# A change to a kernel

A Trainium2 kernel in Tile for eight cores. Each change is traced through the code before it is run; then its result is given, and at the end why.

## The inputs

From the reference program:

~~~python
kernel_name = 'mk_adaln_d1_jaxref_r8_544310'
~~~

The reference program's inputs, by name, type and shape, before any split over the cores:

~~~text
L0_attn_hidden_states: bfloat16 [8, 512, 128]
L0_attn_ln1_g: bfloat16 [128]
L0_attn_ln1_b: bfloat16 [128]
L0_attn_ln2_g: bfloat16 [128]
L0_attn_ln2_b: bfloat16 [128]
L0_attn_q_U: bfloat16 [128, 16, 48]
L0_attn_q_V: bfloat16 [16, 48, 8]
L0_attn_q_b: bfloat16 [16, 8]
L0_attn_k_U: bfloat16 [128, 16, 48]
L0_attn_k_V: bfloat16 [16, 48, 8]
L0_attn_k_b: bfloat16 [16, 8]
L0_attn_v_U: bfloat16 [128, 16, 48]
L0_attn_v_V: bfloat16 [16, 48, 8]
L0_attn_v_b: bfloat16 [16, 8]
L0_attn_out_U: bfloat16 [128, 96]
L0_attn_out_V: bfloat16 [96, 128]
L0_attn_out_b: bfloat16 [128]
L0_attn_fc1_U: bfloat16 [128, 64]
L0_attn_fc1_V: bfloat16 [64, 512]
L0_attn_fc1_b: bfloat16 [512]
L0_attn_fc2_U: bfloat16 [512, 64]
L0_attn_fc2_V: bfloat16 [64, 128]
L0_attn_fc2_b: bfloat16 [128]
L0_ffn_norm_weight: bfloat16 [128]
L0_ffn_router_w: bfloat16 [8, 128]
L0_ffn_sw1: bfloat16 [128, 512]
L0_ffn_sb1: bfloat16 [512]
L0_ffn_sw2: bfloat16 [512, 128]
L0_ffn_sb2: bfloat16 [128]
L0_ffn_ew1: bfloat16 [8, 128, 512]
L0_ffn_eb1: bfloat16 [8, 512]
L0_ffn_ew2: bfloat16 [8, 512, 128]
L0_ffn_eb2: bfloat16 [8, 128]
L0_c: bfloat16 [8, 128]
L0_wmod: bfloat16 [128, 768]
~~~

## The kernel

This version passes the check below.

~~~python
import contextlib
from concourse import mybir, bass
F = mybir.dt.float32
B = mybir.dt.bfloat16
R = mybir.dt.float32r
I32 = mybir.dt.int32
A = mybir.ActivationFunctionType
OP = mybir.AluOpType
AX = mybir.AxisListType
CORES = ("core_a", "core_b", "hbm")
NEG = -1.0e30
P = 128
NT = 4
def input_shard_spec():
    return {
        "L0_attn_hidden_states": (CORES, None, None),
        "L0_c": (CORES, None),
    }
def kernel(tc, ins, outs):
    nc = tc.nc
    g = lambda n: ins["L0_" + n]
    with (
        tc.sbuf_pool(name="per", bufs=1) as per,
        tc.sbuf_pool(name="wk", bufs=2) as wk,
        contextlib.ExitStack() as stack,
    ):
        ps0 = tc.psum_pool(name="ps0", bufs=2)
        ps = ps0.__enter__()
        dma = [nc.sync, nc.scalar, nc.gpsimd]
        def T(shape, dt, name):
            return per.tile(shape, dt, name=name)
        ccol = T([P, 1], B, "ccol")
        nc.scalar.dma_start(out=ccol[:], in_=g("c").rearrange("a p -> p a"))
        wmod = T([P, 768], B, "wmod")
        nc.scalar.dma_start(out=wmod[:], in_=g("wmod")[:, :])
        nc.scalar.preload_act_table_set("natural_log_exp_and_others")
        x_bf = T([P, NT, P], B, "x_bf")
        nc.sync.dma_start(out=x_bf[:], in_=g("attn_hidden_states")[0].rearrange("(n p) d -> p n d", p=P))
        U = {}
        V = {}
        for w in "kqv":
            U[w] = T([P, 768], B, "U" + w)
            V[w] = T([P, 6, 8], B, "V" + w)
        ldU = lambda w, e: e.dma_start(out=U[w][:], in_=g("attn_%s_U" % w).rearrange("d h r -> d (h r)"))
        ldV = lambda w, e: e.dma_start(out=V[w][:], in_=g("attn_%s_V" % w).rearrange("h r e -> (h r) e").rearrange("(p j) e -> p j e", j=6))
        ldU("k", nc.sync)
        ldV("k", nc.sync)
        ldU("q", nc.sync)
        ldV("q", nc.sync)
        prmA = T([4, P], B, "prmA")
        for r0, nm in ((0, "attn_k_b"), (1, "attn_q_b")):
            nc.sync.dma_start(out=prmA[r0:r0 + 1, :], in_=g(nm)[:, :].rearrange("h e -> (h e)").rearrange("(a p) -> a p", p=P))
        nc.sync.dma_start(out=prmA[2:3, :], in_=g("attn_ln1_g").rearrange("(a p) -> a p", p=P))
        nc.sync.dma_start(out=prmA[3:4, :], in_=g("attn_ln1_b").rearrange("(a p) -> a p", p=P))
        ldU("v", nc.sync)
        ldV("v", nc.sync)
        outU = T([P, 96], B, "outU")
        nc.sync.dma_start(out=outU[:], in_=g("attn_out_U")[:, :])
        outV = T([96, P], B, "outV")
        nc.sync.dma_start(out=outV[:], in_=g("attn_out_V")[:, :])
        prm = T([64, P], B, "prm")
        r = 0
        rows = {}
        for nm, n in (("attn_v_b", 1), ("attn_ln2_g", 1), ("attn_ln2_b", 1), ("attn_fc1_b", 4), ("ffn_norm_weight", 1),
                      ("ffn_sb1", 4), ("ffn_eb1", 32), ("ffn_router_w", 8)):
            ap = g(nm)
            src = ap[:, :] if len(ap.shape) == 2 else ap
            if len(ap.shape) == 1:
                src = ap.rearrange("(a p) -> a p", p=P)
            elif nm == "ffn_eb1":
                src = ap.rearrange("e (c p) -> (e c) p", p=P)
            elif nm == "attn_v_b":
                src = ap[:, :].rearrange("h e -> (h e)").rearrange("(a p) -> a p", p=P)
            nc.sync.dma_start(out=prm[r:r + n, :], in_=src)
            rows[nm] = r
            r += n
        nrows = r
        brow = T([1, 2, P], B, "brow")
        nc.sync.dma_start(out=brow[:, 0, :], in_=g("attn_out_b").rearrange("(a p) -> a p", a=1))
        nc.sync.dma_start(out=brow[:, 1, :], in_=g("attn_fc2_b").rearrange("(a p) -> a p", a=1))
        f1U = T([P, 64], B, "f1U")
        nc.sync.dma_start(out=f1U[:], in_=g("attn_fc1_U")[:, :])
        f1V = T([64, 512], B, "f1V")
        nc.sync.dma_start(out=f1V[:], in_=g("attn_fc1_V")[:, :])
        f2U = T([P, 4, 64], B, "f2U")
        nc.sync.dma_start(out=f2U[:], in_=g("attn_fc2_U").rearrange("(c p) r -> p c r", p=P))
        f2V = T([64, P], B, "f2V")
        nc.sync.dma_start(out=f2V[:], in_=g("attn_fc2_V")[:, :])
        eb2 = T([9, P], B, "eb2")
        nc.sync.dma_start(out=eb2[0:8, :], in_=g("ffn_eb2")[:, :])
        nc.sync.dma_start(out=eb2[8:9, :], in_=g("ffn_sb2").rearrange("(a p) -> a p", a=1))
        w1 = T([P, 9, 512], B, "w1")
        w2 = T([P, 9, 4, P], B, "w2")
        onesb = T([P, P], B, "onesb")
        nc.vector.memset(onesb[:], 1.0)
        zer = T([P, 512], B, "zer")
        nc.vector.memset(zer[:], 0.0)
        ident = T([P, P], B, "ident")
        nc.gpsimd.affine_select(out=ident[:], in_=onesb[:], compare_op=OP.is_equal, fill=0.0, base=0,
                                pattern=[[-1, P]], channel_multiplier=1)
        hm0 = T([P, 16], B, "hm0")
        hmask = T([P, 16], B, "hmask")
        nc.gpsimd.affine_select(out=hm0[:], in_=onesb[:, 0:16], compare_op=OP.is_ge, fill=0.0, base=0,
                                pattern=[[-8, 16]], channel_multiplier=1)
        nc.gpsimd.affine_select(out=hmask[:], in_=hm0[:], compare_op=OP.is_ge, fill=0.0, base=7,
                                pattern=[[8, 16]], channel_multiplier=-1)
        mA = T([P, P], B, "mA")
        nc.gpsimd.affine_select(out=mA[:], in_=zer[:, 0:P], compare_op=OP.is_ge, fill=NEG, base=0,
                                pattern=[[-1, P]], channel_multiplier=1)
        epsc = T([P, 1], F, "epsc")
        nc.vector.memset(epsc[:], 1e-5)
        kmask = T([P, 4], F, "kmask")
        nc.vector.tensor_reduce(kmask[:], hmask[:].rearrange("p (j hh) -> p hh j", j=4), axis=AX.X, op=OP.add)
        identR = T([P, P], R, "identR")
        nc.vector.tensor_copy(identR[:], ident[:])
        Va = T([P, NT, 16, 9], B, "Va")
        comb = T([P, NT, 8], F, "comb")
        cbb = T([P, NT, 9], B, "cbb")
        nhalf = T([P, 4], F, "nhalf")
        st = {}
        def act_rsqrt(out, var, n, tag):
            lv = wk.tile([P, n], F, name="lv" + tag)
            nc.scalar.activation(lv[:], var, A.Ln, bias=epsc[:])
            st["exp"] = nc.scalar.activation(out, lv[:], A.Exp, scale=-0.5)
        def pool_rsqrt(out, var, eps, n, tag):
            v = wk.tile([P, n], F, name="prs" + tag)
            nc.gpsimd.tensor_scalar(v[:], var, eps, None, op0=OP.add)
            return nc.gpsimd.tensor_tensor(out, v[:], nhalf[:, 0:n], op=OP.pow)
        ca = wk.tile([P, 1], F, name="ca")
        nc.vector.scalar_tensor_tensor(ca[:], ccol[:], -1.0, ccol[:], op0=OP.mult, op1=OP.max)
        ce = wk.tile([P, 1], F, name="ce")
        nc.scalar.activation(ce[:], ca[:], A.Exp, scale=-1.0)
        cn = wk.tile([P, 1], F, name="cn")
        nc.vector.scalar_tensor_tensor(cn[:], ccol[:], 0.0, ce[:], op0=OP.is_ge, op1=OP.max)
        cd = wk.tile([P, 1], F, name="cd")
        nc.vector.tensor_scalar(cd[:], ce[:], 1.0, None, op0=OP.add)
        nc.vector.tensor_mul(cn[:], cn[:], ccol[:])
        nc.vector.reciprocal(cd[:], cd[:])
        nc.vector.tensor_mul(cn[:], cn[:], cd[:])
        csil = T([P, P], B, "csil")
        nc.vector.tensor_scalar(csil[:], onesb[:], cn[:], None, op0=OP.mult)
        mod = T([P, 6, P], F, "mod")
        warm_ps = ps.tile([P, 512], F, name="dmy", bufs=1)
        def warm(n):
            for _ in range(n):
                nc.tensor.matmul(warm_ps[:], lhsT=onesb[:], rhs=zer[:], start=True, stop=True)
        pe_pro = tc.manual_schedule(engines={mybir.EngineType.PE})
        pe_pro.__enter__()
        warm(5)
        ups = {}
        def fold_t(w):
            ups[w] = ps.tile([P, 768], B, name="ex")
            for j in range(6):
                nc.tensor.transpose(ups[w][:, j * P:(j + 1) * P], U[w][:].rearrange("d (p j) -> d j p", j=6)[:, j, :], ident[:])
        fold_t("k")
        mps = ps.tile([P, 512], F, name="acc")
        nc.tensor.matmul(mps[:, 0:256], lhsT=csil[:], rhs=wmod[:, 0:256], start=True, stop=True)
        fold_t("q")
        warm(3)
        scA = T([P, P], F, "scA")
        nc.vector.tensor_scalar(scA[:], mps[:, P:2 * P], 1.0, None, op0=OP.add)
        nc.scalar.copy(mod[:, 0, :], mps[:, 0:P])
        def stats(src_of, n, tag):
            st = wk.tile([P, n, 6], F, name="st" + tag)
            mv = wk.tile([P, n, 2], F, name="mv" + tag)
            for i in range(n):
                nc.vector.bn_stats(st[:, i, :], src_of(i))
            for i in range(n):
                nc.vector.bn_aggr(mv[:, i, :], st[:, i, :])
            return mv
        bc = lambda t, n=NT: t.unsqueeze(1).to_broadcast([P, n, P])
        mv = stats(lambda i: x_bf[:, i, :], NT, "x")
        rs = wk.tile([P, NT], F, name="rsx")
        act_rsqrt(rs[:], mv[:, :, 1], NT, "x")
        h = T([P, NT, P], F, "h")
        xn = T([P, NT, P], F, "xn")
        n1 = T([P, NT, P], R, "n1")
        for i in range(NT):
            nc.vector.scalar_tensor_tensor(xn[:, i, :], x_bf[:, i, :], mv[:, i, 0:1], scA[:], op0=OP.subtract, op1=OP.mult)
        for i in range(NT):
            nc.vector.scalar_tensor_tensor(h[:, i, :], xn[:, i, :], rs[:, i:i + 1], mod[:, 0, :], op0=OP.mult, op1=OP.add)
        mv = stats(lambda i: h[:, i, :], NT, "h")
        rs = wk.tile([P, NT], F, name="rsh")
        act_rsqrt(rs[:], mv[:, :, 1], NT, "h")
        nmr = wk.tile([P, NT], F, name="nmrh")
        nc.vector.scalar_tensor_tensor(nmr[:], mv[:, :, 0], -1.0, rs[:], op0=OP.mult, op1=OP.mult)
        for i in range(NT):
            if i % 2:
                nc.scalar.activation(n1[:, i, :], h[:, i, :], A.Identity, bias=nmr[:, i:i + 1], scale=rs[:, i:i + 1])
            else:
                nc.vector.tensor_scalar(n1[:, i, :], h[:, i, :], mv[:, i, 0:1], rs[:, i:i + 1], op0=OP.subtract, op1=OP.mult)
        h_dram = nc.dram_tensor("h_rows", [512, P], F, kind="Internal")
        nc.sync.dma_start(out=h_dram[:, :].rearrange("(n p) d -> p n d", p=P), in_=h[:])
        hp = T([P, NT, P], F, "hp")
        xp = T([P, NT, P], B, "xp")
        ISQ = 1.0 / (8.0 ** 0.5)
        Wfv = T([P, P], R, "Wfv")
        vbd = {}
        Wf = {}
        for w in "kqv":
            vbd[w] = T([P, 6, 16, 8], B, "vbd" + w)
            nc.gpsimd.tensor_tensor(vbd[w][:], V[w][:].unsqueeze(2).to_broadcast([P, 6, 16, 8]),
                                    hmask[:].unsqueeze(1).unsqueeze(3).to_broadcast([P, 6, 16, 8]), op=OP.mult)
        nc.gpsimd.memset(Va[:, :, :, 8:9], 1.0)
        nc.gpsimd.memset(cbb[:], 1.0)
        nc.gpsimd.memset(nhalf[:], -0.5)
        def fold(w):
            vb = vbd[w]
            ut = T([P, 768], B, "ut" + w)
            nc.scalar.copy(ut[:], ups[w][:])
            wps = ps.tile([P, 512], F, name="mx")
            for j in range(6):
                nc.tensor.matmul(wps[:, 0:P], lhsT=ut[:, j * P:(j + 1) * P], rhs=vb[:, j, :, :].rearrange("p h e -> p (h e)"),
                                 start=(j == 0), stop=(j == 5))
            Wf[w] = Wfv if w == "v" else T([P, P], R, "Wf" + w)
            nc.scalar.activation(Wf[w][:], wps[:, 0:P], A.Copy, scale=ISQ if w == "q" else 1.0)
        fold("k")
        fold("q")
        cpa = ps.tile([P, 512], B, name="pv", bufs=1)
        nc.tensor.transpose(cpa[:, 0:4], prmA[:], ident[0:4, 0:4])
        colA = T([P, 4], F, "colA")
        nc.vector.tensor_copy(colA[:], cpa[:, 0:4])
        qbs = T([P, 1], F, "qbs")
        nc.vector.tensor_scalar(qbs[:], colA[:, 1:2], ISQ, None, op0=OP.mult)
        kbm = T([P, 4], F, "kbm")
        nc.vector.tensor_scalar(kbm[:], kmask[:], colA[:, 0:1], None, op0=OP.mult)
        warm(6)
        fold_t("v")
        x1T = T([P, 512], R, "x1T")
        xps = [ps.tile([P, 512], F, name="acc") for _ in range(2)]
        for i in (2, 3, 0, 1):
            nc.tensor.matmul(xps[i // 2][:, (i % 2) * P:(i % 2 + 1) * P], lhsT=n1[:, i, :], rhs=identR[:], start=True, stop=True)
        nc.vector.tensor_scalar(x1T[:, 256:512], xps[1][:, 0:256], colA[:, 2:3], colA[:, 3:4], op0=OP.mult, op1=OP.add)
        nc.scalar.activation(x1T[:, 0:256], xps[0][:, 0:256], A.Identity, bias=colA[:, 3:4], scale=colA[:, 2:3])
        warm(2)
        fold("v")
        warm(1)
        pe_pro.__exit__(None, None, None)
        ps0.__exit__(None, None, None)
        psA = stack.enter_context(tc.psum_pool(name="psA", bufs=1, reuse_waits="tile"))
        psB_cm = tc.psum_pool(name="psB", bufs=1, reuse_waits="tile")
        psB = psB_cm.__enter__()
        def ext(dt=F, w=512):
            return psA.tile([P, w], dt, name="oth", bufs=1)
        def sct():
            return psB.tile([P, 2, 512], F, name="sc", bufs=3)
        QT = T([P, 512], R, "QT")
        KT = T([P, 4, 512], R, "KT")
        kps = sct()
        nc.tensor.matmul(kps[:, 0, :], lhsT=Wf["k"][:], rhs=x1T[:], start=True, stop=True)
        qps = sct()
        nc.tensor.matmul(qps[:, 0, :], lhsT=Wf["q"][:], rhs=x1T[:], start=True, stop=True)
        nc.scalar.activation(KT[:, 0, :], kps[:, 0, :], A.Identity, bias=kbm[:, 0:1], scale=kmask[:, 0:1])
        nc.vector.tensor_scalar(QT[:, 256:512], qps[:, 0, 256:512], qbs[:], None, op0=OP.add)
        KF = T([P, 512], F, "KF")
        nc.vector.tensor_scalar(KF[:], kps[:, 0, :], colA[:, 0:1], None, op0=OP.add)
        for hh in range(1, 4):
            nc.gpsimd.tensor_scalar(KT[:, hh, :], KF[:], kmask[:, hh:hh + 1], None, op0=OP.mult)
        nc.gpsimd.dma_start(out=w1[:, 8, :], in_=g("ffn_sw1")[:, :])
        nc.gpsimd.dma_start(out=w2[:, 8, :, :], in_=g("ffn_sw2").rearrange("(c p) o -> p c o", p=P))
        for e2 in range(4):
            nc.gpsimd.dma_start(out=w1[:, 2 * e2:2 * e2 + 2, :], in_=g("ffn_ew1")[2 * e2:2 * e2 + 2].rearrange("e d h -> d e h"))
            nc.gpsimd.dma_start(out=w2[:, 2 * e2:2 * e2 + 2, :, :], in_=g("ffn_ew2")[2 * e2:2 * e2 + 2].rearrange("e (c p) o -> p e c o", p=P))
        nc.gpsimd.dma_start(out=hp[:].rearrange("p (g o) d -> p g o d", o=2), in_=h_dram[:, :].rearrange("(g p o) d -> p g o d", g=2, o=2))
        nc.gpsimd.dma_start(out=xp[:].rearrange("p (g o) d -> p g o d", o=2), in_=g("attn_hidden_states")[0].rearrange("(g p o) d -> p g o d", g=2, o=2))
        nc.vector.tensor_scalar(QT[:, 0:256], qps[:, 0, 0:256], qbs[:], None, op0=OP.add)
        def make_v():
            vps = ext()
            for i in range(NT):
                nc.tensor.matmul(vps[:, i * P:(i + 1) * P], lhsT=x1T[:, i * P:(i + 1) * P], rhs=Wfv[:], start=True, stop=True)
            nc.vector.tensor_copy(Va[:, :, :, 0:8], vps[:].rearrange("p (n h e) -> p n h e", n=NT, h=16))
        col = T([P, 64], F, "col")
        rw = T([P, 8], B, "rw")
        C = lambda nm, k=0: col[:, rows[nm] + k:rows[nm] + k + 1]
        def columns():
            cps = ext(B, 1024)
            nc.tensor.transpose(cps[:, 0:nrows], prm[0:nrows, :], ident[0:nrows, 0:nrows])
            nc.vector.tensor_copy(col[:, 0:nrows], cps[:, 0:nrows])
            nc.gpsimd.tensor_copy(rw[:], col[:, rows["ffn_router_w"]:rows["ffn_router_w"] + 8])
            vbb = st["vbb"] = T([P, P], B, "vbb")
            nc.gpsimd.tensor_scalar(vbb[:], onesb[:], C("attn_v_b"), 1.0, op0=OP.mult, op1=OP.mult)
        ouT = T([96, P], B, "ouT")
        fT = T([64, 5, P], B, "fT")
        Wo = T([P, P], B, "Wo")
        F1 = T([P, 512], B, "F1")
        F2 = T([P, 4, P], B, "F2")
        brows = T([P, 2, P], F, "brows")
        hb = T([P, NT, P], F, "hb")
        def ffold1():
            tps = ext(B, 1024)
            nc.tensor.transpose(tps[0:96, 0:P], outU[:], ident[:])
            nc.tensor.transpose(tps[0:64, P:2 * P], f1U[:], ident[:])
            for cki in range(4):
                nc.tensor.transpose(tps[0:64, (2 + cki) * P:(3 + cki) * P], f2U[:, cki, :], ident[:])
            nc.vector.tensor_copy(ouT[:], tps[0:96, 0:P])
            nc.vector.tensor_copy(fT[:], tps[0:64, P:6 * P].rearrange("p (a b) -> p a b", b=P))
        def ffold2():
            wps = ext()
            nc.tensor.matmul(wps[:, 0:P], lhsT=ouT[:], rhs=outV[:], start=True, stop=True)
            nc.vector.tensor_copy(Wo[:], wps[:, 0:P])
        def ffold3():
            wps = ext()
            nc.tensor.matmul(wps[:], lhsT=fT[:, 0, :], rhs=f1V[:], start=True, stop=True)
            nc.vector.tensor_copy(F1[:], wps[:])
        def ffold4():
            wps = ext()
            for cki in range(4):
                nc.tensor.matmul(wps[:, cki * P:(cki + 1) * P], lhsT=fT[:, 1 + cki, :], rhs=f2V[:], start=True, stop=True)
            nc.vector.tensor_mul(F2[:], wps[:].rearrange("p (a b) -> p a b", b=P), bc(gate["a"][:]))
        scB = T([P, P], F, "scB")
        xg = T([P, NT, P], F, "xg")
        def scale_w2():
            for e in (8, 0, 1, 2, 3, 4, 5, 6, 7):
                nc.gpsimd.tensor_mul(w2[:, e, :, :], w2[:, e, :, :], bc(gate["b"][:]))
                if e == 8:
                    nc.gpsimd.tensor_mul(eb2[:], eb2[:], gate["b"][0:9, :])
        gate = {}
        def mod_rest():
            mp2 = ext()
            nc.tensor.matmul(mp2[:], lhsT=csil[:], rhs=wmod[:, 256:768], start=True, stop=True)
            nc.vector.tensor_copy(mod[:, 2:6, :], mp2[:].rearrange("p (a b) -> p a b", b=P))
            for nm, i in (("a", 2), ("b", 5)):
                s = T([P, P], F, "gs" + nm)
                nc.gpsimd.tensor_scalar(s[:], mod[:, i, :], 0.0, 2.0, op0=OP.is_ge, op1=OP.mult)
                nc.gpsimd.tensor_scalar(s[:], s[:], -1.0, 1.0, op0=OP.add, op1=OP.mult)
                gt = T([P, P], F, "gate" + nm)
                nc.gpsimd.tensor_mul(gt[:], s[:], mod[:, i, :])
                nc.gpsimd.tensor_scalar(gt[:], gt[:], 0.25, 1.0, op0=OP.max, op1=OP.mult)
                nc.gpsimd.tensor_mul(gt[:], gt[:], s[:])
                gate[nm] = gt
            nc.gpsimd.tensor_scalar(scB[:], mod[:, 4, :], 1.0, 1.0, op0=OP.add, op1=OP.mult)
        def ffold5():
            bps = ext()
            nc.tensor.matmul(bps[:, 0:P], lhsT=st["vbb"][:], rhs=Wo[:], start=True, stop=False, skip_group_check=True)
            nc.tensor.matmul(bps[:, 0:P], lhsT=onesb[0:1, :], rhs=brow[:, 0, :], start=False, stop=True, skip_group_check=True)
            nc.tensor.matmul(bps[:, P:2 * P], lhsT=onesb[0:1, :], rhs=brow[:, 1, :], start=True, stop=True, skip_group_check=True)
            nc.vector.tensor_copy(brows[:], bps[:, 0:2 * P].rearrange("p (a b) -> p a b", b=P))
            nc.gpsimd.tensor_add(hb[:], hp[:], bc(brows[:, 0, :]))
            t = T([P, P], F, "gfb")
            nc.gpsimd.tensor_mul(t[:], gate["a"][:], brows[:, 1, :])
            nc.gpsimd.tensor_add(xg[:], xp[:], bc(t[:]))
        rj = lambda j: slice(32 * j, 32 * j + 32)
        units = [(3, jp, (hh,)) for hh in range(4) for jp in range(2)]
        units += [(2, jp, (hh,)) for hh in range(4) for jp in range(2)]
        units += [(1, jp, (2 * x, 2 * x + 1)) for x in range(2) for jp in range(2)]
        units += [(0, jp, (0, 1, 2, 3)) for jp in range(2)]
        pTs = {}
        pvt = {}
        def pvtile(G):
            st["pv"] = psA.tile([P, 512], F, name="pv", bufs=1)
            pvt[G] = st["pv"][:, 0:288].rearrange("p (a h e) -> p a h e", a=2, e=9)
        def warm2(n):
            for _ in range(n):
                nc.tensor.matmul(st["pv"][:, 288:512], lhsT=onesb[:], rhs=zer[:, 0:224], start=True, stop=True, skip_group_check=True)
        pvtile(0)
        def front(u):
            s, jp, hhs = units[u]
            W = (s + 1) * P
            n = len(hhs)
            sc = sct()
            for k, hh in enumerate(hhs):
                for b in range(2):
                    j = 2 * jp + b
                    nc.tensor.matmul(sc[:, b, k * W:(k + 1) * W], lhsT=QT[rj(j), s * P:(s + 1) * P], rhs=KT[rj(j), hh, 0:W],
                                     start=(k == 0), stop=False, skip_group_check=True)
            for k in range(n):
                for b in range(2):
                    nc.tensor.matmul(sc[:, b, (k + 1) * W - P:(k + 1) * W], lhsT=ident[:], rhs=mA[:], start=False, stop=True, skip_group_check=True)
            small = u == len(units) - 1
            nm = wk.tile([P, 2, n], B if small else F, name="nm%d" % n, bufs=4)
            nc.vector.tensor_reduce(nm[:], sc[:, :, 0:n * W].rearrange("p b (k w) -> p b k w", w=W), axis=AX.X, op=OP.max, negate=True)
            def finish():
                ex = wk.tile([P, 2, n, W], B, name="ex%d" % (n * W), bufs=4)
                if small:
                    for b in range(2):
                        nc.tensor.matmul(sc[:, b, :].rearrange("p (k w) -> p k w", w=W), lhsT=ident[:],
                                         rhs=nm[:, b, :].unsqueeze(2).to_broadcast([P, n, W]), start=False, stop=True, skip_group_check=True)
                    st["exp"] = nc.scalar.activation(ex[:].rearrange("p b n w -> p b (n w)"), sc[:], A.Exp)
                else:
                    for b in range(2):
                        for k in range(n):
                            st["exp"] = nc.scalar.activation(ex[:, b, k, :], sc[:, b, k * W:(k + 1) * W], A.Exp, bias=nm[:, b, k:k + 1])
                pT = wk.tile([P, 2, n, s + 1, P], B, name="pT%d" % (n * W), bufs=6)
                nc.sync.dma_start_transpose(out=pT[:].rearrange("p b n k q -> p (b n k) q"), in_=ex[:].rearrange("p b n w -> p (b n w)"))
                pTs[u] = pT
            return finish
        def back(u):
            s, jp, hhs = units[u]
            G = 0 if s >= 2 else 1
            if G not in pvt:
                pvtile(G)
            pT = pTs.pop(u)
            for b in range(2):
                for k, hh in enumerate(hhs):
                    hd = 4 * (2 * jp + b) + hh
                    for kt in range(s + 1):
                        nc.tensor.matmul(pvt[G][:, s % 2, hd, :], lhsT=pT[:, b, k, kt, :], rhs=Va[:, kt, hd, :],
                                         start=(kt == 0), stop=(kt == s), skip_group_check=True)
        def normalise(G):
            ctx = T([P, 2, 16, 8], B, "ctx%d" % G)
            rd = wk.tile([P, 2, 16], F, name="rd")
            nc.vector.reciprocal(rd[:], pvt[G][:, :, :, 8])
            nc.vector.tensor_mul(ctx[:], pvt[G][:, :, :, 0:8], rd[:].unsqueeze(3).to_broadcast([P, 2, 16, 8]))
            return ctx
        G1, G2 = (2, 2), (0, 2)
        fillers = [None, make_v, None, mod_rest, None, columns, None, ffold1, None, ffold2, None, ffold3, None, ffold4, None, ffold5, scale_w2]
        xm = T([P, NT, P], F, "xm")
        x2T = T([P, 512], B, "x2T")
        nT = T([P, 512], B, "nT")
        cbT = T([9, 512], B, "cbT")
        nosync = mybir.DependencyInfo(mybir.DependencyClass.NoSync, mybir.DependencyReason.DATA)
        def mid(G, ctx, oth):
            t0, n = G
            N = n * P
            sl = slice(t0 * P, t0 * P + N)
            tg = slice(t0, t0 + n)
            v2 = lambda t: t.rearrange("p (a b) -> p a b", b=P)
            cp = oth(B, 1024)
            for o in range(n):
                nc.tensor.transpose(cp[:, o * P:(o + 1) * P], ctx[:, o, :, :].rearrange("p h e -> p (h e)"), ident[:])
            cT = wk.tile([P, N], B, name="cT")
            nc.vector.tensor_copy(cT[:], cp[:, 0:N])
            yield
            ap = oth()
            for o in range(n):
                nc.tensor.matmul(ap[:, o * P:(o + 1) * P], lhsT=cT[:, o::2], rhs=Wo[:], start=True, stop=True)
            h2 = wk.tile([P, n, P], F, name="h2")
            nc.vector.tensor_add(h2[:], v2(ap[:, 0:N]), hb[:, tg, :])
            if t0 == 0:
                yield
            mv2 = stats(lambda o: h2[:, o, :], n, "m")
            rs2 = wk.tile([P, n], F, name="rs2")
            if t0 == 2:
                act_rsqrt(rs2[:], mv2[:, :, 1], n, "m")
                po = None
            else:
                po = pool_rsqrt(rs2[:], mv2[:, :, 1], 1e-5, n, "a")
            xh = wk.tile([P, n, P], F, name="xh")
            xi = nc.gpsimd.tensor_mul(xh[:], h2[:], bc(gate["a"][:], n))
            if po:
                tc.add_manual_dep(xi.ins, po.ins.name, nosync, reason="the root first")
            nc.gpsimd.tensor_add(xh[:], xh[:], xg[:, tg, :])
            yield
            n2 = wk.tile([P, n, P], B, name="n2")
            for o in range(n):
                nc.vector.tensor_scalar(n2[:, o, :], h2[:, o, :], mv2[:, o, 0:1], rs2[:, o:o + 1], op0=OP.subtract, op1=OP.mult)
            tp = oth(B, 1024)
            for o in range(n):
                nc.tensor.transpose(tp[:, o * P:(o + 1) * P], n2[:, o, :], ident[:])
            nc.vector.tensor_scalar(x2T[:, sl], tp[:, 0:N], C("attn_ln2_g"), C("attn_ln2_b"), op0=OP.mult, op1=OP.add)
            yield
            gl = wk.tile([P, 4, N], B, name="gl")
            for c2 in range(2):
                hp = psC.tile([P, 512], F, name="ha", bufs=3)
                for c in (2 * c2, 2 * c2 + 1):
                    o = (c % 2) * N
                    nc.tensor.matmul(hp[:, o:o + N], lhsT=F1[:, c * P:(c + 1) * P], rhs=x2T[:, sl], start=True, stop=True)
                for c in (2 * c2, 2 * c2 + 1):
                    o = (c % 2) * N
                    gi = nc.scalar.activation(gl[:, c, :], hp[:, o:o + N], A.Gelu_apprx_tanh, bias=C("attn_fc1_b", c))
                    tc.add_manual_dep(gi.ins, st["exp"].ins.name, nosync, reason="one table load")
            yield
            mp = oth()
            for c in range(4):
                for o in range(n):
                    nc.tensor.matmul(mp[:, o * P:(o + 1) * P], lhsT=gl[:, c, o * P:(o + 1) * P], rhs=F2[:, c, :], start=(c == 0 and o == 0), stop=(c == 3),
                                     skip_group_check=True)
            nc.vector.tensor_add(xm[:, tg, :], v2(mp[:, 0:N]), xh[:])
            mv3 = stats(lambda o: xm[:, t0 + o, :], n, "m")
            rs3 = wk.tile([P, n], F, name="rs3")
            pool_rsqrt(rs3[:], mv3[:, :, 1], 1e-5, n, "b")
            h3 = wk.tile([P, n, P], F, name="h3")
            for o in range(n):
                nc.vector.scalar_tensor_tensor(h3[:, o, :], xm[:, t0 + o, :], mv3[:, o, 0:1], scB[:], op0=OP.subtract, op1=OP.mult)
            yield
            for o in range(n):
                nc.vector.scalar_tensor_tensor(h3[:, o, :], h3[:, o, :], rs3[:, o:o + 1], mod[:, 3, :], op0=OP.mult, op1=OP.add)
            sq = wk.tile([P, P], F, name="sq")
            ms = wk.tile([P, n], F, name="ms")
            for o in range(n):
                nc.vector.tensor_tensor_reduce(sq[:], h3[:, o, :], h3[:, o, :], 1.0 / 128.0, 1e-8, OP.mult, OP.add, ms[:, o:o + 1])
            rr = wk.tile([P, n], F, name="rr")
            nc.gpsimd.tensor_tensor(rr[:], ms[:], nhalf[:, 0:n], op=OP.pow)
            yield
            nn = wk.tile([P, n, P], B, name="nn")
            for o in range(n):
                nc.vector.tensor_scalar(nn[:, o, :], h3[:, o, :], rr[:, o:o + 1], None, op0=OP.mult)
            tp = oth(B, 1024)
            for o in range(n):
                nc.tensor.transpose(tp[:, o * P:(o + 1) * P], nn[:, o, :], ident[:])
            nc.vector.tensor_scalar(nT[:, sl], tp[:, 0:N], C("ffn_norm_weight"), None, op0=OP.mult)
            yield
            lp = oth()
            for o in range(n):
                nc.tensor.matmul(lp[:, o * 8:o * 8 + 8], lhsT=nT[:, (t0 + o) * P:(t0 + o + 1) * P], rhs=rw[:], start=True, stop=True)
            pr = wk.tile([P, n, 8], F, name="pr")
            nc.scalar.activation(pr[:], lp[:, 0:n * 8].rearrange("p (a b) -> p a b", b=8), A.Tanh, scale=0.5)
            yield
            nc.vector.tensor_scalar(pr[:], pr[:], 0.5, 0.5, op0=OP.mult, op1=OP.add)
            m8 = wk.tile([P, n, 8], F, name="m8")
            pm = wk.tile([P, n, 8], F, name="pm")
            for o in range(n):
                nc.vector.max(m8[:, o, :], pr[:, o, :])
            for o in range(n):
                nc.vector.scalar_tensor_tensor(pm[:, o, :], pr[:, o, :], m8[:, o, 1:2], pr[:, o, :], op0=OP.is_ge, op1=OP.mult)
            dn = wk.tile([P, n], F, name="dn")
            nc.vector.tensor_reduce(dn[:], pm[:], axis=AX.X, op=OP.add)
            nc.vector.tensor_scalar(dn[:], dn[:], 1e-6, None, op0=OP.add)
            nc.vector.reciprocal(dn[:], dn[:])
            nc.vector.tensor_mul(cbb[:, tg, 0:8], pm[:], dn[:].unsqueeze(2).to_broadcast([P, n, 8]))
            nc.vector.tensor_mul(comb[:, tg, :], pm[:], dn[:].unsqueeze(2).to_broadcast([P, n, 8]))
            yield
            tp = oth(B, 1024)
            for o in range(n):
                nc.tensor.transpose(tp[0:9, o * P:(o + 1) * P], cbb[:, t0 + o, :], ident[:])
            nc.vector.tensor_copy(cbT[:, sl], tp[0:9, 0:N])
            yield
        acc = T([P, NT, P], F, "moeacc")
        mine = T([P, NT, P], B, "mine")
        seen = set()
        split = ((8, 2), (8, 0), (1, 0), (3, 0))
        def hidden(e, t0, n):
            N = n * P
            hs = wk.tile([P, 4, 512], B, name="hs", bufs=4)
            bias = lambda c: C("ffn_sb1", c) if e == 8 else C("ffn_eb1", e * 4 + c)
            per_bank = 512 // N
            def step(c0):
                if n == 4:
                    act = c0 != 1
                else:
                    act = c0 == 0 or (e, t0) not in split
                hp = psC.tile([P, 512], F, name="ha" if act else "hd", bufs=3 if act else 1)
                for c in range(c0, c0 + per_bank):
                    o = (c - c0) * N
                    nc.tensor.matmul(hp[:, o:o + N], lhsT=w1[:, e, c * P:(c + 1) * P], rhs=nT[:, t0 * P:t0 * P + N], start=True, stop=True)
                for c in range(c0, c0 + per_bank):
                    o = (c - c0) * N
                    if act:
                        nc.scalar.activation(hs[:, c, 0:N], hp[:, o:o + N], A.Relu, bias=bias(c))
                    else:
                        nc.vector.tensor_scalar(hs[:, c, 0:N], hp[:, o:o + N], bias(c), 0.0, op0=OP.add, op1=OP.max)
            return hs, [lambda c0=c0: step(c0) for c0 in range(0, 4, per_bank)]
        todo = []
        def output(e, t0, n, hs, last=()):
            box = []
            def step(o):
                if not box:
                    box.append(psC.tile([P, 512], F, name="acc", bufs=2))
                op_ = box[0][:, o * P:(o + 1) * P]
                t = t0 + o
                for c in range(4):
                    nc.tensor.matmul(op_, lhsT=hs[:, c, o * P:(o + 1) * P], rhs=w2[:, e, c, :], start=(c == 0), stop=(c == 3 and e != 8))
                if e == 8:
                    nc.tensor.matmul(op_, lhsT=cbT[:, t * P:(t + 1) * P], rhs=eb2[:], start=False, stop=True)
                if o == n - 1:
                    todo.append(combine)
            def combine():
                if e == 8:
                    sl = slice(t0, t0 + n)
                    nc.vector.tensor_add(acc[:, sl, :], box[0][:, 0:n * P].rearrange("p (a b) -> p a b", b=P), (acc if t0 in seen else xm)[:, sl, :])
                else:
                    for k in range(n):
                        t = t0 + k
                        nc.vector.scalar_tensor_tensor((mine if t in last else acc)[:, t, :], box[0][:, k * P:(k + 1) * P], comb[:, t, e:e + 1],
                                                       (acc if t in seen else xm)[:, t, :], op0=OP.mult, op1=OP.add)
                seen.update(range(t0, t0 + n))
            return [lambda o=o: step(o) for o in range(n)]
        def weave(a, b):
            steps = [((i + 0.5) / len(a), 0, f) for i, f in enumerate(a)] + [((i + 0.5) / len(b), 1, f) for i, f in enumerate(b)]
            for _, _, f in sorted(steps, key=lambda x: x[:2]):
                f()
        def warm3(n):
            if n:
                w = psC.tile([P, 512], F, name="hd", bufs=1)
                for _ in range(n):
                    nc.tensor.matmul(w[:], lhsT=onesb[:], rhs=zer[:], start=True, stop=True)
        with tc.manual_schedule(engines={mybir.EngineType.PE}):
            pend = {}
            backs = list(range(16))
            hook = {}
            for u in range(len(units) + 1):
                if u < len(units):
                    pend[u] = front(u)
                if u - 1 in pend:
                    pend.pop(u - 1)()
                want = u - 5 if u < 17 else {17: 14, 18: 16}.get(u, 16)
                while backs and backs[0] < want:
                    back(backs.pop(0))
                if u == 18:
                    ctx1 = normalise(0)
                    m1 = mid(G1, ctx1, ext)
                if u in (19, 20):
                    next(m1)
                warm2(0)
                f = fillers.pop(0) if fillers else None
                if f:
                    f()
        with tc.manual_schedule(engines={mybir.EngineType.PE, mybir.EngineType.DVE}):
            next(m1)
            psB_cm.__exit__(None, None, None)
            psC = stack.enter_context(tc.psum_pool(name="psC", bufs=2, reuse_waits="tile"))
            next(m1)
            for u in range(16, len(units) - 1):
                back(u)
            next(m1)
            back(len(units) - 1)
            ctx2 = normalise(1)
            m2 = mid(G2, ctx2, lambda dt=F, w=512: psA.tile([P, w], dt, name="pv", bufs=1))
            warm3(4)
            next(m1)
            next(m2)
            next(m2)
            warm3(2)
            next(m1)
            warm3(2)
            jobs = [(e, 2, 2) for e in (0, 1, 2, 3, 4, 8)] + [(e, 0, 4) for e in (5, 6, 7)] + [(e, 0, 2) for e in (8, 0, 1, 2, 3, 4)]
            extra = {0: [m2, m1], 1: [m2, m2, m1], 2: [m2, m1], 3: [m2], 4: [m2], 5: [m2], 6: [m2], 7: [m2]}
            queue = []
            for i in range(len(jobs) + 2):
                hn, sn = hidden(*jobs[i]) if i < len(jobs) else (None, [])
                so = []
                if i >= 2:
                    (e, t0, n), hc = queue.pop(0)
                    so = output(e, t0, n, hc, (2, 3) if e == 7 else (0, 1) if i == len(jobs) + 1 else ())
                weave(sn, so)
                if hn:
                    queue.append((jobs[i], hn))
                for m in extra.get(i, ()):
                    next(m)
                while todo:
                    todo.pop(0)()
        for G in (G1, G2):
            every = T([P, 8, 2 * P], B, "every%d" % G[0])
            with tc.collective(replica_groups=[list(range(8))], shared_outs=[every[:]], sems=1) as cc:
                (recv,) = cc.sems
                cc.remote_dma_broadcast_einops(every[:], mine[:, G[0]:G[0] + 2, :].rearrange("p n d -> p (n d)"), remote_sem=recv, repeat="R p f -> S p R f")
                cc.wait_inc(recv, 16, acquire=[every[:]])
            s0 = G[0] * P
            nc.sync.dma_start(out=outs[0][:, s0:s0 + 2 * P, :].rearrange("r (p o) d -> p r (o d)", o=2), in_=every[:])
~~~

## The check

Each version is built for the chip and then run in the instruction-level simulator with its race detector on. The run must end, and the outputs must be finite and agree with the reference within bounds. A version can fail by a data race, a semaphore race, a deadlock, NaN or inf, wrong values, a read of memory that it has not written, or a refusal by the build. The simulator fills memory that was never written with NaN and refuses most reads of bytes that still belong to an earlier tile. Tile gives a tile its slot at its first write; tiles of one tag take their slots in the order in which the code first writes them, while other ready work may be reordered; a deadlock over slots is found when the kernel is built. The race detector takes semaphore waits and drains, with what follows from them, as order. Queue order serves between TensorE's matmuls and transposes, except in the row-tile case below; on another engine it does not order a compute instruction's write after an earlier compute instruction's read, whatever the distance. It also counts as data races, when nothing orders them, two engines on one PSUM bank and 32-partition quadrant, reads included; two matmuls from different row tiles of one tiling mode into one bank and quadrant; and two Pool instructions in which different Q7 cores both read or both write the same 16 partitions, the cores being counted from each operand's start partition. A wait on an engine's compute instruction covers its earlier compute instructions. Most reads of SBUF or PSUM bytes last written under another tensor's name are refused, padding included.

## Change 1, to the kernel above

~~~diff
--- before.py
+++ after.py
@@ -261,8 +261,6 @@
         for e2 in range(4):
             nc.gpsimd.dma_start(out=w1[:, 2 * e2:2 * e2 + 2, :], in_=g("ffn_ew1")[2 * e2:2 * e2 + 2].rearrange("e d h -> d e h"))
             nc.gpsimd.dma_start(out=w2[:, 2 * e2:2 * e2 + 2, :, :], in_=g("ffn_ew2")[2 * e2:2 * e2 + 2].rearrange("e (c p) o -> p e c o", p=P))
-        nc.gpsimd.dma_start(out=hp[:].rearrange("p (g o) d -> p g o d", o=2), in_=h_dram[:, :].rearrange("(g p o) d -> p g o d", g=2, o=2))
-        nc.gpsimd.dma_start(out=xp[:].rearrange("p (g o) d -> p g o d", o=2), in_=g("attn_hidden_states")[0].rearrange("(g p o) d -> p g o d", g=2, o=2))
         nc.vector.tensor_scalar(QT[:, 0:256], qps[:, 0, 0:256], qbs[:], None, op0=OP.add)
         def make_v():
             vps = ext()
@@ -310,6 +308,8 @@
         scB = T([P, P], F, "scB")
         xg = T([P, NT, P], F, "xg")
         def scale_w2():
+            nc.gpsimd.dma_start(out=hp[:].rearrange("p (g o) d -> p g o d", o=2), in_=h_dram[:, :].rearrange("(g p o) d -> p g o d", g=2, o=2))
+            nc.gpsimd.dma_start(out=xp[:].rearrange("p (g o) d -> p g o d", o=2), in_=g("attn_hidden_states")[0].rearrange("(g p o) d -> p g o d", g=2, o=2))
             for e in (8, 0, 1, 2, 3, 4, 5, 6, 7):
                 nc.gpsimd.tensor_mul(w2[:, e, :, :], w2[:, e, :, :], bc(gate["b"][:]))
                 if e == 8:
~~~

### Trace

1. The hunks.
Hunk 1 removes two Pool-queue DMAs: the load of `hp` (f32, [128, 4, 128]) from `h_dram`, and the load of `xp` (bf16, same shape) from `attn_hidden_states`. They stood after the expert-weight loads.
Hunk 2 puts the same two statements at the head of the body of `scale_w2`, ahead of its `tensor_mul` loop. Shapes, patterns, queue and tiles stay the same. No PSUM bank, pool tag or explicit semaphore changes.

2. Names. Does `scale_w2` see the right `hp`? `hp = T([P, NT, P], F, "hp")` is bound in the kernel body. The other bindings, `hp = psC.tile(...)`, are local to `mid` and to `step` within `hidden`. `scale_w2` binds neither name, so its closure takes the SBUF tile. `h_dram` and `g` are also in the kernel's scope. The names resolve.

3. Operand legality. The out views `hp[:].rearrange("p (g o) d -> p g o d", o=2)` have shape [128, 2, 2, 128]; the DRAM views `(g p o) d -> p g o d` with g=2, o=2 give p=128 and the same shape. Source and destination dtypes are f32/f32 and B against the input as before the move. Partitions are in dim 0 on the SBUF side. Nothing new in the operands.

4. Where does the body now run? Definition is not execution: `scale_w2` runs when popped from `fillers`. The list by index is 0 None, 1 make_v, 2 None, 3 mod_rest, 4 None, 5 columns, 6 None, 7 ffold1, 8 None, 9 ffold2, 10 None, 11 ffold3, 12 None, 13 ffold4, 14 None, 15 ffold5, 16 scale_w2. `units` has 8+8+4+2 = 22 entries, so `u` runs 0 to 22 and one entry is popped per trip. At u=0 None is popped, at u=7 ffold1, at u=15 ffold5, at u=16 scale_w2, and from u=17 the list is empty. The two loads are therefore traced at u=16.

5. Who reads `hp` and `xp`? `ffold5` has `nc.gpsimd.tensor_add(hb[:], hp[:], bc(brows[:, 0, :]))` and `nc.gpsimd.tensor_add(xg[:], xp[:], bc(t[:]))`. It is called at u=15, one trip before the loads. Is there any other writer under either name? A search of the printed code finds only the `T(...)` calls, which write nothing, and the two DMAs. So at u=15 both tiles are read with no earlier write in program order.

6. Could scheduling rescue this? Only PE is under the manual schedule here, so Pool work may be reordered while ready. Yet dependencies are taken from the traced order: at u=15 the add is a reader with no producer, and the DMA at u=16 becomes a write after that read, which must wait for it. Reordering cannot put the DMA ahead of the add. The add thus sees bytes that nothing has filled under these names.

7. What follows from that read? `hp` and `xp` are in pool `per` with bufs=1 and unique names, so no earlier generation of the tag holds valid data. Their first write comes after the read. The simulator fills unwritten memory with NaN, and most reads of bytes that last belonged to another name are refused. Either way, the access itself is the fault; NaN in `hb` and then in `h2` would come only after it. A build-time objection to a read before the slot is given is conceivable, but no printed line states one.

8. Remaining places. The `h_dram` write, `nc.sync.dma_start(out=h_dram[:, :]...`, is traced long before u=16, so the later load is still after its producer. In `scale_w2`, `w2` and `eb2` are loaded before the loop and `gate["b"]` is made by `mod_rest` at u=3; the DMAs in front touch neither. The late DMAs against the Pool adds form a write after read, and Tile tracks it. No cycle appears: the DMA waits for the add, and the add waits for `brows` and not for the DMA.

9. Weighing. One fault is certain on every schedule: `ffold5` at u=15 consumes `hp` and `xp` before `scale_w2` at u=16 loads them. The read of unwritten memory is met first; NaN in the outputs would be its consequence, and a refusal by the build is the lesser alternative. The forecast is a read of memory never written.

Verdict before the run: it reads memory that it has not written, or goes out of bounds (chance of passing: 2 in 100).

### Result

The version read memory that it had not written, or went out of bounds.

~~~text
concourse.bass_interp.WorkerFailure: Worker process crashed during simulation: 1 (exit code 1), 2 (exit code 1), 3 (exit code 1), 4 (exit code 1), 5 (exit code 1), 6 (exit code 1), 7 (exit code 1), 8 (exit code 1)
Worker 1 raised RuntimeError: Attempt to read data for sbuf tensor hp_270 (id: 59) accessed memory that's uninitialized
(The other workers' errors are in this exception's `raised`, and on stderr.)
~~~

## Trying a fix

Step 5 found this: `hp_270` is the SBUF tile `hp`, read by the `hb` add in `ffold5` at u=15, before `scale_w2` loads it at u=16; `xp` has the same slip. Swapping these two `fillers` entries mends both and keeps the loads in `scale_w2`.

~~~diff
--- before.py
+++ after.py
@@ -404,5 +404,5 @@
             return ctx
         G1, G2 = (2, 2), (0, 2)
-        fillers = [None, make_v, None, mod_rest, None, columns, None, ffold1, None, ffold2, None, ffold3, None, ffold4, None, ffold5, scale_w2]
+        fillers = [None, make_v, None, mod_rest, None, columns, None, ffold1, None, ffold2, None, ffold3, None, ffold4, None, scale_w2, ffold5]
         xm = T([P, NT, P], F, "xm")
         x2T = T([P, 512], B, "x2T")
~~~

With `scale_w2` at u=15 and `ffold5` at u=16, both loads precede their adds, so each add waits for its DMA. `gate["b"]` exists since u=3, and `hb` and `xg` are written before `m1` is made at u=18. The new risk is the later `ext()` tile and `brows` copy in the fixed PE order, but `oth` has no other user between, so no slot cycle appears. Chance of passing: 93 in 100.

The patched version passed the check.

The run confirms that the swapped order passes the check; the patched version was not run on a chip. It cures the fault: both adds now follow their loads. The two loads stay in `scale_w2`, so the change is kept. Given up is the old order of the fillers: the adds that make `hb` and `xg` are now traced after the multiplies on `w2` and `eb2`. The head of `ffold5` is another place where the code would admit the loads.

## Why change 1 failed

The deciding rule is the check's: most reads of memory that the version has not written are refused, a `tensor_add`'s among them. Dependencies follow the traced order, so no scheduling can put a later load ahead of such a read. Before the change the two loads stood in the kernel body, ahead of the loop that calls the fillers.

A chip would be harmed too, by the code's own order: `hb` and `xg` would be formed from whatever SBUF held, and both feed the output through `h2` and `xh`. Not run on a chip.

The trace in hindsight. Step 5 decided it, resting on step 4's count of `fillers`. Step 7 left open whether the build would object first; the message shows that the program was built and stopped in simulation, on the read itself. It names only `hp`; the `xp` half of the finding rests on the code. The patched version mends both at once, so its pass does not test the two halves apart.

To carry over. When a load is moved into a function that is called elsewhere, here from a list, work out the position at which that function is called and compare it with the position of every reader of the loaded tile.
